# A change to a kernel

A Trainium2 kernel in raw Bass. Each change is traced through the code before it is run; then its result is given, and at the end why.

## The inputs

From the reference program:

~~~python
kernel_name = 'mk_adj_ffn_d2_adj_256_c34b57'
~~~

The reference program's inputs, by name, type and shape:

~~~text
x: float32 [3327, 256]
adj: float32 [3327, 3327]
L0_gnn_W: float32 [256, 256]
L0_ffn_Wg: float32 [8, 256]
L0_ffn_bg: float32 [8]
L0_ffn_W1: float32 [8, 1024, 256]
L0_ffn_b1: float32 [8, 1024]
L0_ffn_W2: float32 [8, 256, 1024]
L0_ffn_b2: float32 [8, 256]
L1_gnn_W: float32 [256, 256]
L1_gnn_b: float32 [256]
L1_ffn_ln_w: float32 [256]
L1_ffn_ln_b: float32 [256]
L1_ffn_W: float32 [256, 256]
L1_ffn_b: float32 [256]
~~~

## The kernel

This version passes the check below. Parts that the changes do not touch are left out, as marked.

~~~python
from contextlib import ExitStack
import concourse.bass as bass
from concourse import mybir
F32 = mybir.dt.float32
F32R = mybir.dt.float32r
U32 = mybir.dt.uint32
I32 = mybir.dt.int32
ALU = mybir.AluOpType
ACT = mybir.ActivationFunctionType
AX = mybir.AxisListType
P = 128
N = 3327
NT = (N + P - 1) // P
NPAD = NT * P
LAST = N - (NT - 1) * P
D = 256
KD = D // P
E = 8
# ... lines 19 to 22 left out
PT = 3
PANEL = PT * P
PANELS = NT // PT
LT = NT - PANELS * PT
LPANEL = LT * P
CT = 2
# ... lines 29 to 31 left out
TW = 256
REG = ((N + TW - 1) // TW + 1) * TW
TILES = (2 * N + E * (TW - 1)) // TW
# ... lines 35 to 40 stand in the diff
        self.ones = sb("ones", [P, P])
        self.negones = sb("negones", [P, P])
        self.before = sb("before", [P, P])
        self.valid = sb("valid", [P, P])
        self.mhalf = sb("mhalf", [P, NT])
# ... lines 46 to 58 stand in the diff
def tensors(nc, stack):
    def sb(name, shape, dt=F32):
        return stack.enter_context(nc.sbuf_tensor(name, shape, dt))
    def ps(name, shape, dt=F32):
        return stack.enter_context(nc.psum_tensor(name, shape, dt))
    return sb, ps
def semaphores(nc, stack, tag):
    held = []
    def clear():
        nc.clear_and_free_semaphores(held)
        nc.all_engine_barrier()
    stack.callback(clear)
    def sem(name):
        held.append(nc.alloc_semaphore(f"{tag}_{name}"))
        return held[-1]
    return sem
def constants_block(nc, g):
    with ExitStack() as ctx:
        sem = semaphores(nc, ctx, "const")
        filled = sem("filled")
        block = ctx.enter_context(nc.Block())
        @block.gpsimd
        def _(pool):
# ... lines 82 to 84 left out
            pool.memset(g.mhalf[:], -0.5).then_inc(filled, 1)
            pool.wait_ge(filled, 1)
            pool.affine_select(out=g.ident[:], in_=g.ident[:], compare_op=ALU.not_equal, fill=1.0, base=0,
                               pattern=[[-1, P]], channel_multiplier=1)
            pool.affine_select(out=g.before[:], in_=g.ones[:], compare_op=ALU.is_gt, fill=0.0, base=0,
                               pattern=[[1, P]], channel_multiplier=-1)
# ... lines 91 to 97 stand in the diff
        ring = sb("deg_ring", [P, CHUNKS, CW])
        part = sb("deg_part", [P, 3, PANEL])
        colsum = sb("deg_colsum", [P, NPAD])
# ... lines 101 to 104 left out
        rstd = sb("sup_rstd", [P, NT])
# ... lines 106 to 111 left out
        has = sb("sup_has", [P, NT])
        root = sb("sup_root", [P, NT])
# ... lines 114 to 119 stand in the diff
        parts_done = sem("parts_done")
        colsum_done = sem("colsum_done")
        dchain = sem("dchain")
        stats_done, norm_done = sem("stats_done"), sem("norm_done")
        pchain = sem("pchain")
        xn_done, tr_done, xnT_done, mm_done, sup_done = (sem(n) for n in ("xn", "tr", "xnT", "mm", "sup"))
        deg_mm, deg_done, dinv_done = (sem(n) for n in ("degmm", "deg", "dinv"))
        GROUPS = [(0, 4), (4, 8), (8, CHUNKS)]
        group_of = [next(k for k, (a, b) in enumerate(GROUPS) if a <= c < b) for c in range(CHUNKS)]
        block = ctx.enter_context(nc.Block())
        @block.sync
        def _(sp):
            sp.dma_start(g.x[:], x_in.rearrange("(t p) d -> p t d", p=P)).then_inc(x_loaded, 16)
            sp.dma_start(w[:], w0.rearrange("(k p) n -> p k n", p=P)).then_inc(w_loaded, 16)
            with sp.Fori(0, PANELS) as p:
                for c in range(CHUNKS):
                    if c in (a for a, _ in GROUPS):
                        sp.wait_ge(chunks_used, p * 3 + group_of[c] + 1)
                    sp.dma_start(ring[:, c, :], adjt[bass.ds((p * CHUNKS + c) * P, P), :]).then_inc(chunk_loaded[c], 16)
            for c in range(CHUNKS):
# ... lines 140 to 145 stand in the diff
            dve.sem_inc(chunks_used, 3)
            dve.sem_inc(colsum_done, 1)
            dve.wait_ge(x_loaded, 16)
            for t in range(NT):
                dve.bn_stats(stats[:, t, :], g.x[:, t, :]).then_inc(dchain, 1)
            chain.n = NT
            dve.wait_ge(dchain, NT)
            for t in range(NT):
# ... lines 154 to 159 stand in the diff
                        dve.wait_ge(colsum_done, p + 1)
# ... lines 161 to 163 left out
                    dve.tensor_reduce(part[:, k, :], blocks, AX.X, ALU.add).then_inc(chunks_used, 1)
# ... lines 165 to 174 left out
            dve.tensor_reduce(colsum[:, PANELS * PANEL:NPAD], part[:, :, 0:LPANEL].rearrange("p k i -> p i k"),
                              AX.X, ALU.add).then_inc(colsum_done, 1)
            dve.wait_ge(deg_mm, 1)
            chain(dve.tensor_scalar(deg[:], psD[:], 1.0, None, ALU.add))
            dve.tensor_scalar(has[:], deg[:], 0.0, None, ALU.is_gt)
            dve.tensor_scalar(degc[:], deg[:], 1e-30, None, ALU.max).then_inc(deg_done, 1)
            dve.wait_ge(dinv_done, 2)
            dve.tensor_tensor(g.dinv1[:], root[:], has[:], ALU.mult)
# ... lines 183 to 188 stand in the diff
            pool.tensor_scalar(negshift[:], shift[:], -1.0, 0.0, ALU.mult, ALU.add).then_inc(norm_done, 1)
            pool.wait_ge(deg_done, 1)
            pool.tensor_tensor(g.dinv0[:], deg[:], g.mhalf[:, 0:NT], ALU.pow).then_inc(dinv_done, 1)
            pool.tensor_tensor(root[:], degc[:], g.mhalf[:, 0:NT], ALU.pow).then_inc(dinv_done, 1)
# ... lines 193 to 209 left out
        def _(pe):
# ... lines 211 to 224 left out
            pe.wait_ge(colsum_done, PANELS + 2)
# ... lines 226 to 232 stand in the diff
        sh = sb(f"{tag}_sh", [P, NT, D], F32R)
# ... lines 234 to 241 left out
        stats = sb(f"{tag}_stats", [P, PT, 6])
        mv = sb(f"{tag}_mv", [P, PT, 2])
        veps = sb(f"{tag}_veps", [P, PT])
# ... lines 245 to 250 stand in the diff
        s_done, sh_done, sl_done = sem("s"), sem("sh"), sem("sl")
        hi_done, lo_done, mm_done = sem("hi"), sem("lo"), sem("mm")
        evicted, tr_done, add_done, act_done, x_done = (sem(n) for n in ("evicted", "tr", "add", "act", "x"))
# ... lines 254 to 259 stand in the diff
                panel(p, p)
            with eng.Fori(0, (PANELS - 2) // 2) as i:
                for m in (2, 3):
# ... lines 263 to 268 stand in the diff
            return (m * CHUNKS + c) % 2
        def rows(p, m):
# ... lines 271 to 280 stand in the diff
                        row = (p * CHUNKS + c) * P
                        src = adjt[row:row + P, :] if isinstance(p, int) else adjt[bass.ds(row, P), :]
# ... lines 283 to 289 stand in the diff
                act.wait_ge(s_done, c + 1)
                act.activation(sh[:, c * CT:(c + 1) * CT, :], s_row[:, c * CT:(c + 1) * CT, :],
                               ACT.Copy).then_inc(sh_done, 1)
            def evict(p, m):
                act.wait_ge(mm_done, p * CHUNKS)
                if m >= 2:
                    act.wait_ge(tr_done, p - 1)
                w = width(m - 1)
                for d in range(KD):
                    last = act.activation(out_t[:, d, 0:w], acc[(m - 1) % 2][d][:, 0:w], ACT.Copy)
                last.then_inc(evicted, 1)
            def scale(p, m):
                n, _ = rows(p, m)
                act.wait_ge(add_done, p)
                act.wait_ge(dscale_done, p)
                if m >= 2:
                    act.wait_ge(x_done, p - 1)
                for t in range(n):
                    last = act.activation(delta[:, t, :], plus_s[:, t, :], ACT.Relu if relu else ACT.Copy,
                                          scale=dscale[:, t:t + 1])
                last.then_inc(act_done, 1)
            def normalise(p, m):
# ... lines 312 to 322 stand in the diff
                for c in range(CHUNKS):
# ... lines 324 to 327 left out
                    act.activation(hi[:, parity(m, c), 0:w], raw[:, c, 0:w], ACT.Copy).then_inc(hi_done, 1)
                    if m == 0 and c + 1 < CHUNKS:
                        round_s(c + 1)
                    if m >= 1 and c == 1:
# ... lines 332 to 343 stand in the diff
            def scale_s(c):
                for t in range(c * CT, (c + 1) * CT):
                    if column_scale is None:
# ... lines 347 to 351 left out
            def rest_of_s(c):
                tiles = slice(c * CT, (c + 1) * CT)
# ... lines 354 to 356 left out
            def add_s(p, m):
                n, tiles = rows(p, m)
                if m >= 2:
                    dve.wait_ge(act_done, p - 1)
                dve.tensor_copy(dscale[:, 0:n], dinv[:, tiles]).then_inc(dscale_done, 1)
                dve.wait_ge(tr_done, p)
                if m == 1:
                    dve.wait_ge(s_done, CHUNKS)
                dve.tensor_tensor(plus_s[:, 0:n, :], psT[:, 0:n, 0:D], s_row[:, tiles, :], ALU.add).then_inc(add_done, 1)
            def add_to_x(p, m):
                n, tiles = rows(p, m)
                dve.wait_ge(act_done, p)
                dve.tensor_tensor(g.x[:, tiles, :], g.x[:, tiles, :], delta[:, 0:n, :], ALU.add).then_inc(x_done, 1)
# ... lines 370 to 379 left out
            def aggregate(p, m):
                n, _ = rows(p, m)
                if m >= 2:
                    dve.wait_ge(shift_done, p - 1)
                wait_apart(dve, st_done, p, passed)
# ... lines 385 to 390 stand in the diff
                    scale_s(1)
                    rest_of_s(0)
                for c in range(CHUNKS):
                    w = CT * width(m)
                    dve.wait_ge(hi_done, p * CHUNKS + (c + 1))
                    dve.tensor_tensor(lo[:, parity(m, c), 0:w], raw[:, c, 0:w],
                                      hi[:, parity(m, c), 0:w].bitcast(F32), ALU.subtract).then_inc(lo_done, 1)
# ... lines 398 to 401 left out
                    if m >= 1:
# ... lines 403 to 417 stand in the diff
                if m >= 2:
                    pool.wait_ge(hn_done, p - 1)
                pool.wait_ge(eps_done, p)
                pool.tensor_tensor(rstd[:, 0:n], veps[:, 0:n], g.mhalf[:, 0:n], ALU.pow).then_inc(rstd_done, 1)
                pool.wait_ge(rstd_done, p)
# ... lines 423 to 429 stand in the diff
                n, _ = rows(p, m)
# ... lines 431 to 440 stand in the diff
                    if m >= 2 and c == 0:
# ... lines 442 to 446 left out
                    for q in range(CT):
                        j = c * CT + q
                        cols = slice(q * w, (q + 1) * w)
                        for d in range(KD):
                            fs = slice(d * P, (d + 1) * P)
                            for k, (s, a) in enumerate(((sh, hi), (sh, lo), (sl, hi))):
# ... lines 453 to 643 stand in the diff
        sem = semaphores(nc, ctx, "moe")
        HALF = TW // P
# ... lines 646 to 655 left out
        meta = sb("moe_meta", [P, 2, HALF, 2], U32)
# ... lines 657 to 663 left out
        zero = sb("moe_zero", [(ROWS - NPAD) // 4, D])
# ... lines 665 to 689 left out
        passed = sem("passed")
        pairs = HB // 2
        DCH = NCH - len(POOL_CH)
        block = ctx.enter_context(nc.Block())
# ... lines 694 to 913 left out
        sb, ps = tensors(nc, ctx)
        sem = semaphores(nc, ctx, "std")
# ... lines 916 to 920 left out
        rstd = sb("std_rstd", [P, NT])
# ... lines 922 to 933 left out
        psT = [ps(f"std_psT{k}", [P, KD, P]) for k in range(2)]
# ... lines 935 to 940 left out
        dchain, stats_done, pchain, norm_done = sem("dchain"), sem("stats"), sem("pchain"), sem("norm")
        xn_done, tr_done, xnT_done, mm_done, z_done = (sem(n) for n in ("xn", "tr", "xnT", "mm", "z"))
        sum_done, mean_done, zc_done, sq_done, var_mm = (sem(n) for n in ("sum", "mean", "zc", "sq", "varmm"))
        var_done, root_done, diag_done, bc_done = (sem(n) for n in ("var", "root", "diag", "bc"))
        block = ctx.enter_context(nc.Block())
        FIRST = NT // 2
        @block.sync
        def _(sp):
            rows = x_rows[0:NPAD, :].rearrange("(t p) d -> p t d", p=P)
            sp.dma_start(g.x[:, 0:FIRST, :], rows[:, 0:FIRST, :]).then_inc(x_loaded[0], 16)
            sp.dma_start(g.x[:, FIRST:NT, :], rows[:, FIRST:NT, :]).then_inc(x_loaded[1], 16)
            sp.dma_start(w[:], w1.rearrange("(k p) n -> p k n", p=P)).then_inc(w_loaded, 16)
            sp.dma_start(b[:], b1).then_inc(w_loaded, 16)
# ... lines 954 to 985 left out
        def _(pool):
            chain = Chain(pool, pchain)
            pool.wait_ge(stats_done, 1)
            chain(pool.tensor_tensor(rstd[:], veps[:], g.mhalf[:, 0:NT], ALU.pow))
            chain(pool.tensor_tensor(shift[:], mv[:, :, 0], rstd[:], ALU.mult))
            pool.tensor_scalar(negshift[:], shift[:], -1.0, 0.0, ALU.mult, ALU.add).then_inc(norm_done, 1)
            pool.wait_ge(var_done, 1)
            pool.tensor_tensor(std[:], var[:], half[:], ALU.pow).then_inc(root_done, 1)
# ... lines 994 to 1048 left out
def steps_block(nc, g, wt_in, lw_in, lb_in, b_in, h0, out):
    with ExitStack() as ctx:
        sb, ps = tensors(nc, ctx)
        sem = semaphores(nc, ctx, "ffn")
        Q = 2
        G = NT // Q
        W = Q * D
        BODY = 4
        R = 4
# ... lines 1058 to 1074 left out
        rstd = sb("ffn_rstd", [P, NT])
# ... lines 1076 to 1079 left out
        psT = [ps(f"ffn_psT{k}", [P, Q * KD, P]) for k in range(R)]
        psH = [ps(f"ffn_psH{k}", [P, W]) for k in range(R)]
        psW = psT[0][:, 0:Q, :]
        loaded, wprep, delta_done, w_ready = sem("loaded"), sem("wprep"), sem("delta"), sem("w_ready")
# ... lines 1084 to 1088 left out
        summed, stored = sem("summed"), sem("stored")
        passed = sem("passed")
# ... lines 1091 to 1093 left out
        block = ctx.enter_context(nc.Block())
        def run(eng, slot):
            for n in range(2 * G):
                slot(n, n, lambda k: k // 2)
            with eng.Fori(0, (STEPS - 2) // BODY) as i:
                for k in range(BODY * G):
                    slot(i * (BODY * G) + (2 * G + k), 2 * G + k, lambda m: i * (BODY * G // 2) + m // 2)
            for n in range(STEPS * G, END + NORM):
                slot(n, n, lambda k: k // 2)
# ... lines 1103 to 1271 left out
def two_layer_graph_network(nc, x, adjt, adjl, w0, wg, bg, wall, eb1, eb2, w1, b1, ffw, lw, lb, fb, out):
    xn_rows = nc.dram_tensor("xn_rows", (ROWS, D), F32, kind="Internal").ap()
    x_rows = nc.dram_tensor("x_rows", (ROWS, D), F32, kind="Internal").ap()
    table = nc.dram_tensor("slot_table", (SLOTS, 2), U32, kind="Internal").ap()
    with ExitStack() as ctx:
        sb, _ = tensors(nc, ctx)
        g = Shared(sb)
        sched = sb("sched", [1, 2, TILES + 1], I32)
        constants_block(nc, g)
# ... lines 1281 to 1290 stand in the diff
            s_row = sb1("l1_s", [P, NT, D])
            h0 = sb1("l1_h0", [P, NT, D])
            column_scale = sb1("l1_column_scale", [P, D])
# ... lines 1294 to 1327 left out
~~~

## The check

Each version is built for the chip and then run in the instruction-level simulator with its race detector on. The run must end, and the outputs must be finite and agree with the reference within bounds. A version can fail by a data race, a semaphore race, a deadlock, NaN or inf, wrong values, a read of memory that it has not written, or a refusal by the build. The simulator fills memory that was never written with NaN and refuses most reads of bytes that still belong to an earlier tile. The race detector takes semaphore waits and drains, with what follows from them, as order. Queue order serves between TensorE's matmuls and transposes, except in the row-tile case below; on another engine it does not order a compute instruction's write after an earlier compute instruction's read, whatever the distance. It also counts as data races, when nothing orders them, two engines on one PSUM bank and 32-partition quadrant, reads included; two matmuls from different row tiles of one tiling mode into one bank and quadrant; and two Pool instructions in which different Q7 cores both read or both write the same 16 partitions, the cores being counted from each operand's start partition. A wait on an engine's compute instruction covers its earlier compute instructions. Most reads of SBUF or PSUM bytes last written under another tensor's name are refused, padding included.

## Change 1, to the kernel above

~~~diff
--- before.py
+++ after.py
@@ -35,6 +35,7 @@
 SLOTS = E * REG + (TILES + 1) * TW
 ROWS = NPAD + TW
 KMAX = (N + TW - 1) // TW
+INITP = SLOTS // (2 * TW)
 class Shared:
     def __init__(self, sb):
         self.ident = sb("ident", [P, P])
@@ -46,13 +47,31 @@
         self.dinv0 = sb("dinv0", [P, NT])
         self.dinv1 = sb("dinv1", [P, NT])
         self.x = sb("x", [P, NT, D])
+class Routing:
+    def __init__(self, sb, wg, bg, xn_rows, x_rows, table, sched):
+        self.wg, self.bg, self.xn_rows, self.x_rows, self.table, self.sched = wg, bg, xn_rows, x_rows, table, sched
+        self.wg_sb = sb("rt_wg", [P, KD, E])
+        self.bg_sb = sb("rt_bg", [1, E])
+        self.rev_i = sb("rt_rev_i", [P, E], I32)
+        self.rev = sb("rt_rev", [P, E])
+        self.reg_i = sb("rt_reg_i", [P, E], I32)
+        self.reg = sb("rt_reg", [P, E])
+        self.k_i = sb("rt_k_i", [P, KMAX], I32)
+        self.kf = sb("rt_k", [P, KMAX])
+        self.t_i = sb("rt_t_i", [P, TILES + 1], I32)
+        self.tf = sb("rt_t", [P, TILES + 1])
+        self.token = sb("rt_token", [P, NT], U32)
+        self.free = sb("rt_free", [P, PT + 1, E])
 class Chain:
-    def __init__(self, eng, sem):
-        self.eng, self.sem, self.n = eng, sem, 0
+    def __init__(self, eng, sem, passed=None):
+        self.eng, self.sem, self.n, self.passed = eng, sem, 0, passed
     def __call__(self, ins):
-        self.n += 1
+        self.n = self.n + 1
         ins.then_inc(self.sem, 1)
-        self.eng.wait_ge(self.sem, self.n)
+        if self.passed is None:
+            self.eng.wait_ge(self.sem, self.n)
+        else:
+            wait_apart(self.eng, self.sem, self.n, self.passed)
 def wait_apart(eng, sem, value, passed):
     eng.wait_ge(sem, value)
     eng.sem_inc(passed, 1)
@@ -91,7 +110,7 @@
             pool.affine_select(out=g.valid[:], in_=g.ones[:], compare_op=ALU.is_ge, fill=0.0, base=LAST - 1,
                                pattern=[[0, P]], channel_multiplier=-1).then_inc(filled, 1)
             pool.wait_ge(filled, 2)
-def support_block(nc, g, x_in, w0, adjt, adjl, sp_):
+def support_block(nc, g, x_in, w0, adjt, adjl, sp_, route):
     with ExitStack() as ctx:
         sb, ps = tensors(nc, ctx)
         sem = semaphores(nc, ctx, "sup")
@@ -114,6 +133,9 @@
         psT = [ps(f"sup_psT{k}", [P, KD, P]) for k in range(2)]
         psS = [ps(f"sup_psS{k}", [P, D]) for k in range(2)]
         psD = ps("sup_psD", [P, NT])
+        init = sb("rt_init", [INITP, 2, TW, 2], U32)
+        zero = sb("rt_zero", [P, TW // P, D])
+        filled, stored = sem("filled"), sem("stored")
         x_loaded, w_loaded = sem("x_loaded"), sem("w_loaded")
         chunk_loaded = [sem(f"chunk{c}") for c in range(CHUNKS)]
         chunks_used = sem("chunks_used")
@@ -140,6 +162,13 @@
                 if c in (a for a, _ in GROUPS):
                     sp.wait_ge(chunks_used, PANELS * 3 + group_of[c] + 1)
                 sp.dma_start(ring[:, c, 0:LCW], adjl[c * P:(c + 1) * P, :]).then_inc(chunk_loaded[c], 16)
+            sp.wait_ge(filled, 2)
+            sp.dma_start(route.xn_rows[NPAD:ROWS, :].rearrange("(t p) d -> p t d", p=P), zero[:]).then_inc(stored, 16)
+            sp.dma_start(route.table.rearrange("(p m) c -> p m c", p=INITP),
+                         init[:].rearrange("p a m c -> p (a m) c")).then_inc(stored, 16)
+            sp.dma_start(route.wg_sb[:], route.wg.rearrange("(k p) e -> p k e", p=P)).then_inc(stored, 16)
+            sp.dma_start(route.bg_sb[:], route.bg).then_inc(stored, 16)
+            sp.wait_ge(stored, 64)
         @block.vector
         def _(dve):
             chain = Chain(dve, dchain)
@@ -154,6 +183,12 @@
                 last = dve.bn_aggr(mv[:, t, :], stats[:, t, :])
             chain(last)
             dve.tensor_scalar(veps[:], mv[:, :, 1], LN_EPS, None, ALU.add).then_inc(stats_done, 1)
+            dve.wait_ge(filled, 1)
+            dve.tensor_copy(route.rev[:], route.rev_i[:])
+            dve.tensor_copy(route.reg[:], route.reg_i[:])
+            dve.tensor_copy(route.free[:, 0, :], route.reg_i[:])
+            dve.tensor_copy(route.kf[:], route.k_i[:])
+            dve.tensor_copy(route.tf[:], route.t_i[:])
             with dve.Fori(0, PANELS) as p:
                 for k, (a, b) in enumerate(GROUPS):
                     if k == 0:
@@ -183,6 +218,14 @@
         @block.gpsimd
         def _(pool):
             chain = Chain(pool, pchain)
+            pool.iota(route.rev_i[:], [[-1, E]], base=E, channel_multiplier=0)
+            pool.iota(route.reg_i[:], [[REG, E]], base=0, channel_multiplier=0)
+            pool.iota(route.k_i[:], [[TW, KMAX]], base=0, channel_multiplier=0)
+            pool.iota(route.t_i[:], [[1, TILES + 1]], base=0, channel_multiplier=0).then_inc(filled, 1)
+            pool.iota(route.token[:], [[P, NT]], base=0, channel_multiplier=1)
+            pool.iota(init[:, :, :, 0], [[0, 2], [1, TW]], base=NPAD, channel_multiplier=0)
+            pool.memset(init[:, :, :, 1], 0)
+            pool.memset(zero[:], 0.0).then_inc(filled, 1)
             pool.wait_ge(stats_done, 1)
             chain(pool.tensor_tensor(rstd[:], veps[:], g.mhalf[:, 0:NT], ALU.pow))
             chain(pool.tensor_tensor(shift[:], mv[:, :, 0], rstd[:], ALU.mult))
@@ -226,7 +269,7 @@
             for t in range(NT):
                 last = pe.matmul(psD[:, t:t + 1], colsum[:, t * P:(t + 1) * P], g.ones[:, 0:1], start=True, stop=True)
             last.then_inc(deg_mm, 1)
-def graph_block(nc, g, tag, adjt, adjl, s_row, dinv, column_scale, relu, hn):
+def graph_block(nc, g, tag, adjt, adjl, s_row, dinv, column_scale, relu, hn, route=None):
     with ExitStack() as ctx:
         sb, ps = tensors(nc, ctx)
         sem = semaphores(nc, ctx, tag)
@@ -245,6 +288,29 @@
         rstd = sb(f"{tag}_rstd", [P, PT])
         mr = sb(f"{tag}_mr", [P, PT])
         shift = sb(f"{tag}_shift", [P, PT])
+        if route:
+            n2 = [P, PT]
+            hn = sb("rt_hn", [P, 2, PT, D])
+            hT = sb("rt_hT", [P, PT, D])
+            sc = sb("rt_scores", [P, PT, E])
+            sc2 = sb("rt_scores2", [P, PT, E])
+            best = [sb(f"rt_best{k}", n2) for k in range(2)]
+            first_one = [sb(f"rt_first{k}", n2) for k in range(2)]
+            hot = [sb(f"rt_hot{k}", [P, PT, E]) for k in range(2)]
+            work = [sb(f"rt_work{k}", [P, PT, E]) for k in range(2)]
+            chosen = sb("rt_chosen", [P, PT, E])
+            diff = sb("rt_diff", n2)
+            ex = sb("rt_ex", n2)
+            ex1 = sb("rt_ex1", n2)
+            pos = sb("rt_pos", [P, PT, E])
+            slot_f = [sb(f"rt_slotf{k}", n2) for k in range(2)]
+            slot = [sb(f"rt_slot{k}", n2, U32) for k in range(2)]
+            prob = [sb(f"rt_prob{k}", n2) for k in range(2)]
+            meta = sb("rt_meta", [P, 2, PT, 2], U32)
+            psR = ps("rt_psR", [P, 3, PT * E])
+            hback, hT_done, gate_done, chosen_done = sem("hback"), sem("hT"), sem("gate"), sem("chosen")
+            exp_in, exp_out, rank_done, slots_done = sem("exp_in"), sem("exp_out"), sem("rank"), sem("slots")
+            dchain, stored, scattered = sem("dchain"), sem("stored"), sem("scattered")
         acc = [[ps(f"{tag}_acc{b}{d}", [P, PANEL]) for d in range(KD)] for b in range(2)]
         psT = ps(f"{tag}_psT", [P, PT, 512])
         chunk_loaded = [sem(f"chunk{c}") for c in range(CHUNKS)]
@@ -254,6 +320,7 @@
         dscale_done, st_done, aggr_done, hn_done = sem("dscale"), sem("stats"), sem("aggr"), sem("hn")
         eps_done, rstd_done, mr_done, shift_done = sem("eps"), sem("rstd"), sem("mr"), sem("shift")
         passed = sem("passed")
+        LINKS = 12 + 3 + 1 + PT + 1 + 4
         block = ctx.enter_context(nc.Block())
         def run(eng, panel, finish):
             for p in range(2):
@@ -263,6 +330,8 @@
                     panel(i * 2 + m, m)
             panel(PANELS, PANELS)
             finish(PANELS + 1, PANELS + 1)
+            if route:
+                finish(PANELS + 2, PANELS + 2)
         def width(m):
             return PANEL if m < PANELS else LPANEL
         def parity(m, c):
@@ -271,10 +340,28 @@
             n = PT if m <= PANELS else LT
             first = (p - 1) * PT
             return n, (slice(first, first + n) if isinstance(p, int) else bass.ds(first, n))
+        def routed(m):
+            return 0 if m < 2 else PT if m <= PANELS + 1 else LT
         @block.sync
         def _(sp):
+            def store(p, m):
+                n = routed(m)
+                if not route or not n:
+                    return
+                first = (p - 2) * PT
+                tiles = slice(first, first + n) if isinstance(p, int) else bass.ds(first, n)
+                rows_of = slice(first * P, (first + n) * P) if isinstance(p, int) else bass.ds(first * P, n * P)
+                sp.wait_ge(hn_done, p - 1)
+                for to, rows_ in ((route.xn_rows, hn[:, m % 2, 0:n, :]), (route.x_rows, g.x[:, tiles, :])):
+                    sp.dma_start(to[rows_of, :].rearrange("(t p) d -> p t d", p=P), rows_).then_inc(stored, 16)
+            def finish(p, m):
+                store(p, m)
+                if route and m == PANELS + 2:
+                    sp.wait_ge(stored, 32 * (PANELS + 1))
             def panel(p, m):
                 for c in range(CHUNKS):
+                    if c == 4:
+                        store(p, m)
                     if m >= 1:
                         sp.wait_ge(lo_done, p * CHUNKS + (c + 1 - CHUNKS))
                     if m < PANELS:
@@ -283,7 +370,7 @@
                     else:
                         src = adjl[c * P:(c + 1) * P, :]
                     sp.dma_start(raw[:, c, 0:CT * width(m)], src).then_inc(chunk_loaded[c], 16)
-            run(sp, panel, lambda p, m: None)
+            run(sp, panel, finish)
         @block.scalar
         def _(act):
             def round_s(c):
@@ -312,11 +399,25 @@
                 n, _ = rows(p, m)
                 first = (p - 1) * PT
                 act.wait_ge(shift_done, p)
+                if route and m >= 3:
+                    act.wait_ge(stored, (p - 2) * 32)
+                    act.wait_ge(hback, p - 2)
                 for t in range(n):
                     tile = slice(first + t, first + t + 1) if isinstance(p, int) else bass.ds(first + t, 1)
-                    last = act.activation(hn[:, tile, :], g.x[:, tile, :], ACT.Identity, scale=rstd[:, t:t + 1],
+                    to = hn[:, (m - 1) % 2, t:t + 1, :] if route else hn[:, tile, :]
+                    last = act.activation(to, g.x[:, tile, :], ACT.Identity, scale=rstd[:, t:t + 1],
                                           bias=shift[:, t:t + 1])
                 last.then_inc(hn_done, 1)
+            def copy_turned(p, m):
+                n = routed(m)
+                act.wait_ge(hback, p - 1)
+                if m >= 3:
+                    act.wait_ge(gate_done, p - 2)
+                act.activation(hT[:, 0:n, :], psT[:, 0:n, D:2 * D], ACT.Copy).then_inc(hT_done, 1)
+            def exponent(p, m):
+                n = routed(m)
+                act.wait_ge(exp_in, p - 1)
+                act.activation(ex[:, 0:n], diff[:, 0:n], ACT.Exp).then_inc(exp_out, 1)
             def panel(p, m):
                 if m == 0:
                     round_s(0)
@@ -332,12 +433,21 @@
                         evict(p, m)
                     if m >= 1 and c == 6:
                         scale(p, m)
+                    if route and m >= 2 and c == 2:
+                        copy_turned(p, m)
+                    if route and m >= 2 and c == 8:
+                        exponent(p, m)
                 if m >= 1:
                     normalise(p, m)
             def finish(p, m):
-                evict(p, m)
-                scale(p, m)
-                normalise(p, m)
+                if m == PANELS + 1:
+                    evict(p, m)
+                if route:
+                    copy_turned(p, m)
+                    exponent(p, m)
+                if m == PANELS + 1:
+                    scale(p, m)
+                    normalise(p, m)
             run(act, panel, finish)
         @block.vector
         def _(dve):
@@ -385,6 +495,96 @@
                 for t in range(n):
                     last = dve.bn_aggr(mv[:, t, :], stats[:, t, :])
                 last.then_inc(aggr_done, 1)
+            def chain_from(p, k):
+                c = Chain(dve, dchain, passed)
+                c.n = (p - 2) * LINKS + k
+                return c
+            def choose(p, m):
+                n = routed(m)
+                bc = [P, n, E]
+                revb = route.rev[:].unsqueeze(1).broadcast_to(bc)
+                wait_apart(dve, gate_done, p - 1, passed)
+                if m >= 3:
+                    wait_apart(dve, scattered, (p - 2) * (2 * PT * 16), passed)
+                chain = chain_from(p, 0)
+                chain(dve.tensor_copy(sc[:, 0:n, :], psR[:, 0, 0:n * E].rearrange("p (t e) -> p t e", e=E)))
+                for k, s in enumerate((sc, sc2)):
+                    chain(dve.tensor_reduce(best[k][:, 0:n], s[:, 0:n, :], AX.X, ALU.max))
+                    chain(dve.tensor_tensor(work[0][:, 0:n, :], s[:, 0:n, :],
+                                            best[k][:, 0:n].unsqueeze(2).broadcast_to(bc), ALU.is_equal))
+                    chain(dve.tensor_tensor(work[1][:, 0:n, :], work[0][:, 0:n, :], revb, ALU.mult))
+                    chain(dve.tensor_reduce(first_one[k][:, 0:n], work[1][:, 0:n, :], AX.X, ALU.max))
+                    chain(dve.tensor_tensor(hot[k][:, 0:n, :], revb,
+                                            first_one[k][:, 0:n].unsqueeze(2).broadcast_to(bc), ALU.is_equal))
+                    if k == 0:
+                        chain(dve.scalar_tensor_tensor(out=sc2[:, 0:n, :], in0=hot[0][:, 0:n, :], scalar=-3.0e38,
+                                                       in1=sc[:, 0:n, :], op0=ALU.mult, op1=ALU.add))
+                dve.tensor_tensor(diff[:, 0:n], best[1][:, 0:n], best[0][:, 0:n], ALU.subtract).then_inc(exp_in, 1)
+                if m < PANELS + 2:
+                    dve.tensor_tensor(chosen[:, 0:n, :], hot[0][:, 0:n, :], hot[1][:, 0:n, :],
+                                      ALU.add).then_inc(chosen_done, 1)
+                else:
+                    chain(dve.tensor_tensor(chosen[:, 0:n, :], hot[0][:, 0:n, :], hot[1][:, 0:n, :], ALU.add))
+                    dve.tensor_scalar(chosen[:, n - 1, :], chosen[:, n - 1, :], g.valid[:, 0:1], None,
+                                      ALU.mult).then_inc(chosen_done, 1)
+            def give_slots(p, m):
+                n = routed(m)
+                first = (p - 2) * PT
+                tiles = slice(first, first + n) if isinstance(p, int) else bass.ds(first, n)
+                chain = chain_from(p, 12)
+                free = route.free
+                wait_apart(dve, exp_out, p - 1, passed)
+                chain(dve.tensor_scalar(ex1[:, 0:n], ex[:, 0:n], 1.0, None, ALU.add))
+                chain(dve.reciprocal(prob[0][:, 0:n], ex1[:, 0:n]))
+                chain(dve.tensor_tensor(prob[1][:, 0:n], ex[:, 0:n], prob[0][:, 0:n], ALU.mult))
+                for k in range(2):
+                    dve.tensor_copy(meta[:, k, 0:n, 0], route.token[:, tiles])
+                    dve.tensor_copy(meta[:, k, 0:n, 1].bitcast(F32), prob[k][:, 0:n])
+                wait_apart(dve, rank_done, p - 1, passed)
+                if m >= 3:
+                    chain(dve.tensor_copy(free[:, 0, :], free[:, PT, :]))
+                else:
+                    chain.n = chain.n + 1
+                    dve.sem_inc(dchain, 1)
+                for t in range(n):
+                    chain(dve.tensor_tensor(free[:, t + 1, :], free[:, t, :], psR[:, 2, t * E:(t + 1) * E], ALU.add))
+                chain(dve.tensor_tensor(pos[:, 0:n, :], free[:, 0:n, :],
+                                        psR[:, 1, 0:n * E].rearrange("p (t e) -> p t e", e=E), ALU.add))
+                for k in range(2):
+                    chain(dve.tensor_tensor(work[k][:, 0:n, :], hot[k][:, 0:n, :], pos[:, 0:n, :], ALU.mult))
+                    chain(dve.tensor_reduce(slot_f[k][:, 0:n], work[k][:, 0:n, :], AX.X, ALU.add))
+                    last = dve.tensor_copy(slot[k][:, 0:n], slot_f[k][:, 0:n])
+                last.then_inc(slots_done, 1)
+            def schedule():
+                chain = chain_from(PANELS + 3, 0)
+                count = sb("rt_count", [P, E])
+                cmp = sb("rt_cmp", [P, E, KMAX])
+                ntl = sb("rt_ntl", [P, E])
+                cum = sb("rt_cum", [P, E])
+                tb = [P, TILES + 1, E]
+                le = sb("rt_le", tb)
+                le2 = sb("rt_le2", tb)
+                eidx = sb("rt_eidx", [P, TILES + 1])
+                first_t = sb("rt_first_t", [P, TILES + 1])
+                rowf = [sb(f"rt_rowf{k}", [P, TILES + 1]) for k in range(4)]
+                chain(dve.tensor_tensor(count[:], route.free[:, LT, :], route.reg[:], ALU.subtract))
+                bc = [P, E, KMAX]
+                chain(dve.tensor_tensor(cmp[:], count[:].unsqueeze(2).broadcast_to(bc),
+                                        route.kf[:].unsqueeze(1).broadcast_to(bc), ALU.is_gt))
+                chain(dve.tensor_reduce(ntl[:], cmp[:], AX.X, ALU.add))
+                chain(dve.tensor_tensor_scan(cum[:], g.ones[:, 0:E], ntl[:], 0.0, ALU.mult, ALU.add))
+                chain(dve.tensor_tensor(le[:], cum[:].unsqueeze(1).broadcast_to(tb),
+                                        route.tf[:].unsqueeze(2).broadcast_to(tb), ALU.is_le))
+                dve.tensor_reduce(eidx[:], le[:], AX.X, ALU.add)
+                chain(dve.tensor_tensor(le2[:], le[:], ntl[:].unsqueeze(1).broadcast_to(tb), ALU.mult))
+                chain(dve.tensor_reduce(first_t[:], le2[:], AX.X, ALU.add))
+                chain(dve.tensor_tensor(rowf[0][:], route.tf[:], first_t[:], ALU.subtract))
+                chain(dve.tensor_scalar(rowf[1][:], rowf[0][:], float(TW), None, ALU.mult))
+                dve.tensor_scalar(rowf[3][:], eidx[:], float(E - 1), None, ALU.min)
+                chain(dve.scalar_tensor_tensor(out=rowf[2][:], in0=eidx[:], scalar=float(REG), in1=rowf[1][:],
+                                               op0=ALU.mult, op1=ALU.add))
+                dve.tensor_copy(route.sched[:, 0, :], rowf[2][0:1, :])
+                dve.tensor_copy(route.sched[:, 1, :], rowf[3][0:1, :])
             def panel(p, m):
                 if m == 0:
                     scale_s(0)
@@ -403,15 +603,27 @@
                         stage = {4: add_s, 8: add_to_x, 9: statistics, 10: aggregate}.get(c)
                         if stage:
                             stage(p, m)
+                    if route and m >= 2 and c == 6:
+                        choose(p, m)
+                    if route and m >= 2 and c == 11:
+                        give_slots(p, m)
             def finish(p, m):
-                for stage in (add_s, add_to_x, statistics, aggregate):
-                    stage(p, m)
+                if m == PANELS + 1:
+                    add_s(p, m)
+                if route:
+                    choose(p, m)
+                if m == PANELS + 1:
+                    add_to_x(p, m)
+                    statistics(p, m)
+                    aggregate(p, m)
+                if route:
+                    give_slots(p, m)
+                if m == PANELS + 2:
+                    schedule()
             run(dve, panel, finish)
         @block.gpsimd
         def _(pool):
             def scale_and_shift(p, m):
-                if m == 0:
-                    return
                 n, _ = rows(p, m)
                 wait_apart(pool, aggr_done, p, passed)
                 pool.tensor_scalar(veps[:, 0:n], mv[:, 0:n, 1], 1.0, LN_EPS, ALU.mult, ALU.add).then_inc(eps_done, 1)
@@ -423,7 +635,23 @@
                 pool.tensor_tensor(mr[:, 0:n], mv[:, 0:n, 0], rstd[:, 0:n], ALU.mult).then_inc(mr_done, 1)
                 wait_apart(pool, mr_done, p, passed)
                 pool.tensor_scalar(shift[:, 0:n], mr[:, 0:n], -1.0, 0.0, ALU.mult, ALU.add).then_inc(shift_done, 1)
-            run(pool, scale_and_shift, scale_and_shift)
+            def scatter(p, m):
+                n = routed(m)
+                wait_apart(pool, slots_done, p - 1, passed)
+                for t in range(n):
+                    rows_ = LAST if m == PANELS + 2 and t == n - 1 else P
+                    for k in range(2):
+                        pool.indirect_dma_start(route.table,
+                                                bass.IndirectOffsetOnAxis(ap=slot[k][0:rows_, t:t + 1], axis=0),
+                                                meta[0:rows_, k, t, :], None).then_inc(scattered, 16)
+            def panel(p, m):
+                if 1 <= m <= PANELS + 1:
+                    scale_and_shift(p, m)
+                if route and m >= 2:
+                    scatter(p, m)
+                if route and m == PANELS + 2:
+                    pool.wait_ge(scattered, 2 * NT * 16)
+            run(pool, panel, panel)
         @block.tensor
         def _(pe):
             def turn_back(p, m):
@@ -431,10 +659,46 @@
                 pe.wait_ge(evicted, p)
                 if m >= 2:
                     pe.wait_ge(add_done, p - 1)
+                    if route:
+                        pe.wait_ge(hT_done, p - 1)
                 for t in range(n):
                     for d in range(KD):
                         last = pe.transpose(psT[:, t, d * P:(d + 1) * P], out_t[:, d, t * P:(t + 1) * P], g.ident[:])
                 last.then_inc(tr_done, 1)
+            def turn_normed(p, m):
+                pe.wait_ge(hn_done, p - 1)
+                pe.wait_ge(add_done, p - 1)
+                for t in range(routed(m)):
+                    for k in range(KD):
+                        last = pe.transpose(psT[:, t, D + k * P:D + (k + 1) * P], hn[:, m % 2, t, k * P:(k + 1) * P],
+                                            g.ident[:])
+                last.then_inc(hback, 1)
+            def gate(p, m):
+                pe.wait_ge(hT_done, p - 1)
+                if m >= 3:
+                    pe.wait_ge(slots_done, p - 2)
+                for t in range(routed(m)):
+                    to = psR[:, 0, t * E:(t + 1) * E]
+                    for k in range(KD):
+                        pe.matmul(to, hT[:, t, k * P:(k + 1) * P], route.wg_sb[:, k, :], start=(k == 0), stop=False)
+                    last = pe.matmul(to, g.ones[0:1, :], route.bg_sb[0:1, :], start=False, stop=True)
+                last.then_inc(gate_done, 1)
+            def rank(p, m):
+                n = routed(m)
+                flat = chosen[:, 0:n, :].rearrange("p t e -> p (t e)")
+                pe.wait_ge(chosen_done, p - 1)
+                pe.matmul(psR[:, 1, 0:n * E], g.before[:], flat, start=True, stop=True)
+                pe.matmul(psR[:, 2, 0:n * E], g.ones[:], flat, start=True, stop=True).then_inc(rank_done, 1)
+            def finish(p, m):
+                if m == PANELS + 1:
+                    if route:
+                        turn_normed(p, m)
+                    turn_back(p, m)
+                elif route:
+                    turn_normed(p, m)
+                if route:
+                    gate(p, m)
+                    rank(p, m)
             def panel(p, m):
                 w = width(m)
                 for c in range(CHUNKS):
@@ -453,191 +717,15 @@
                                 last = pe.matmul(acc[m % 2][d][:, 0:w], s[:, j, fs], a[:, b, cols],
                                                  start=(j == 0 and k == 0), stop=(j == NT - 1 and k == 2))
                     last.then_inc(mm_done, 1)
+                    if route and m >= 2 and c == 1:
+                        turn_normed(p, m)
                     if m >= 1 and c == 3:
                         turn_back(p, m)
-            run(pe, panel, turn_back)
-def routing_block(nc, g, wg, bg, hn, xn_rows, x_rows, table, sched):
-    with ExitStack() as ctx:
-        sb, ps = tensors(nc, ctx)
-        sem = semaphores(nc, ctx, "route")
-        wg_sb = sb("rt_wg", [P, KD, E])
-        bg_sb = sb("rt_bg", [1, E])
-        zero = sb("rt_zero", [P, TW // P, D])
-        hT = sb("rt_hT", [P, 2, KD, P])
-        sc = sb("rt_scores", [P, NT, E])
-        rev_i = sb("rt_rev_i", [P, E], I32)
-        rev = sb("rt_rev", [P, E])
-        reg_i = sb("rt_reg_i", [P, E], I32)
-        reg = sb("rt_reg", [P, E])
-        k_i = sb("rt_k_i", [P, KMAX], I32)
-        kf = sb("rt_k", [P, KMAX])
-        t_i = sb("rt_t_i", [P, TILES + 1], I32)
-        tf = sb("rt_t", [P, TILES + 1])
-        keep = sb("rt_keep", [P, E, NT])
-        best = [sb(f"rt_best{k}", [P, NT]) for k in range(2)]
-        first = [sb(f"rt_first{k}", [P, NT]) for k in range(2)]
-        hot = [sb(f"rt_hot{k}", [P, NT, E]) for k in range(2)]
-        work = sb("rt_work", [P, NT, E])
-        sc2 = sb("rt_scores2", [P, NT, E])
-        mask = sb("rt_mask", [P, NT, E])
-        diff = sb("rt_diff", [P, NT])
-        ex = sb("rt_ex", [P, NT])
-        ex1 = sb("rt_ex1", [P, NT])
-        prob = [sb(f"rt_prob{k}", [P, NT]) for k in range(2)]
-        tot = sb("rt_tot", [P, E, NT])
-        incl = sb("rt_incl", [P, E, NT])
-        base = sb("rt_base", [P, E, NT])
-        base2 = sb("rt_base2", [P, E, NT])
-        pos = sb("rt_pos", [P, NT, E])
-        slot_f = [sb(f"rt_slotf{k}", [P, NT]) for k in range(2)]
-        slot = [sb(f"rt_slot{k}", [P, NT], U32) for k in range(2)]
-        meta = sb("rt_meta", [P, 2, NT, 2], U32)
-        init = sb("rt_init", [P, SLOTS // P, 2], U32)
-        initf = sb("rt_initf", [P, SLOTS // P])
-        ntl = sb("rt_ntl", [P, E])
-        cmp = sb("rt_cmp", [P, E, KMAX])
-        cum = sb("rt_cum", [P, E])
-        le = sb("rt_le", [P, TILES + 1, E])
-        le2 = sb("rt_le2", [P, TILES + 1, E])
-        eidx = sb("rt_eidx", [P, TILES + 1])
-        first_t = sb("rt_first_t", [P, TILES + 1])
-        rowf = sb("rt_rowf", [P, TILES + 1])
-        rowf2 = sb("rt_rowf2", [P, TILES + 1])
-        psT = [ps(f"rt_psT{k}", [P, KD, P]) for k in range(2)]
-        psG = ps("rt_psG", [P, NT, E])
-        psR = ps("rt_psR", [P, NT * E])
-        psC = ps("rt_psC", [P, NT * E])
-        loaded, iotas, init_done = sem("loaded"), sem("iotas"), sem("init")
-        zero_done, tr_done, hT_done, gate_done = sem("zero"), sem("tr"), sem("hT"), sem("gate")
-        dchain, exp_in, exp_out, mask_done, rank_done = (sem(n) for n in ("dchain", "exp_in", "exp_out", "mask", "rank"))
-        slots_done, sched_done, stored, scattered = (sem(n) for n in ("slots", "sched", "stored", "scattered"))
-        block = ctx.enter_context(nc.Block())
-        @block.sync
-        def _(sp):
-            sp.dma_start(wg_sb[:], wg.rearrange("(k p) e -> p k e", p=P)).then_inc(loaded, 16)
-            sp.dma_start(bg_sb[:], bg).then_inc(loaded, 16)
-            sp.dma_start(xn_rows[0:NPAD, :].rearrange("(t p) d -> p t d", p=P), hn[:]).then_inc(stored, 16)
-            sp.dma_start(x_rows[0:NPAD, :].rearrange("(t p) d -> p t d", p=P), g.x[:]).then_inc(stored, 16)
-            sp.wait_ge(zero_done, 1)
-            sp.dma_start(xn_rows[NPAD:ROWS, :].rearrange("(t p) d -> p t d", p=P), zero[:]).then_inc(stored, 16)
-            sp.wait_ge(init_done, 1)
-            sp.dma_start(table.rearrange("(p m) c -> p m c", p=P), init[:]).then_inc(stored, 16)
-            sp.wait_ge(stored, 64)
-        @block.gpsimd
-        def _(pool):
-            pool.memset(zero[:], 0.0).then_inc(zero_done, 1)
-            pool.iota(rev_i[:], [[-1, E]], base=E, channel_multiplier=0)
-            pool.iota(reg_i[:], [[REG, E]], base=0, channel_multiplier=0)
-            pool.iota(k_i[:], [[TW, KMAX]], base=0, channel_multiplier=0)
-            pool.iota(t_i[:], [[1, TILES + 1]], base=0, channel_multiplier=0)
-            pool.iota(meta[:, :, :, 0], [[0, 2], [P, NT]], base=0, channel_multiplier=1)
-            pool.memset(keep[:], 1.0)
-            pool.iota(init[:, :, 0], [[1, SLOTS // P]], base=0, channel_multiplier=SLOTS // P)
-            pool.memset(init[:, :, 1], 0).then_inc(iotas, 1)
-            pool.wait_ge(iotas, 1)
-            pool.memset(keep[:, :, 0:1], 0.0).then_inc(iotas, 1)
-            pool.wait_ge(slots_done, 1)
-            pool.wait_ge(stored, 64)
-            for t in range(NT):
-                rows = P if t < NT - 1 else LAST
-                for k in range(2):
-                    pool.indirect_dma_start(table, bass.IndirectOffsetOnAxis(ap=slot[k][0:rows, t:t + 1], axis=0),
-                                            meta[0:rows, k, t, :], None).then_inc(scattered, 16)
-            pool.wait_ge(scattered, 16 * 2 * NT)
-        @block.scalar
-        def _(act):
-            for t in range(NT):
-                act.wait_ge(tr_done, t + 1)
-                if t >= 2:
-                    act.wait_ge(gate_done, t - 1)
-                act.activation(hT[:, t % 2], psT[t % 2][:], ACT.Copy).then_inc(hT_done, 1)
-            act.wait_ge(exp_in, 1)
-            act.activation(ex[:], diff[:], ACT.Exp).then_inc(exp_out, 1)
-        @block.tensor
-        def _(pe):
-            pe.wait_ge(loaded, 32)
-            for t in range(NT + 1):
-                if t < NT:
-                    if t >= 2:
-                        pe.wait_ge(hT_done, t - 1)
-                    for k in range(KD):
-                        last = pe.transpose(psT[t % 2][:, k, :], hn[:, t, k * P:(k + 1) * P], g.ident[:])
-                    last.then_inc(tr_done, 1)
-                if t >= 1:
-                    u = t - 1
-                    pe.wait_ge(hT_done, u + 1)
-                    for k in range(KD):
-                        pe.matmul(psG[:, u, :], hT[:, u % 2, k, :], wg_sb[:, k, :], start=(k == 0), stop=False)
-                    pe.matmul(psG[:, u, :], g.ones[0:1, :], bg_sb[0:1, :], start=False, stop=True).then_inc(gate_done, 1)
-            pe.wait_ge(mask_done, 1)
-            flat = mask[:].rearrange("p t e -> p (t e)")
-            pe.matmul(psR[:], g.before[:], flat, start=True, stop=True)
-            pe.matmul(psC[:], g.ones[:], flat, start=True, stop=True).then_inc(rank_done, 1)
-        @block.vector
-        def _(dve):
-            chain = Chain(dve, dchain)
-            dve.wait_ge(iotas, 2)
-            chain(dve.tensor_scalar(init[:, :, 0], init[:, :, 0], TW - 1, None, ALU.bitwise_and))
-            chain(dve.tensor_scalar(initf[:], init[:, :, 0], float(NPAD), None, ALU.add))
-            dve.tensor_copy(init[:, :, 0], initf[:]).then_inc(init_done, 1)
-            dve.tensor_copy(rev[:], rev_i[:])
-            dve.tensor_copy(reg[:], reg_i[:])
-            dve.tensor_copy(kf[:], k_i[:])
-            dve.tensor_copy(tf[:], t_i[:])
-            dve.wait_ge(gate_done, NT)
-            chain(dve.tensor_copy(sc[:], psG[:]))
-            bc = [P, NT, E]
-            scores = [sc, sc2]
-            revb = rev[:].unsqueeze(1).broadcast_to(bc)
-            for k in range(2):
-                s = scores[k]
-                chain(dve.tensor_reduce(best[k][:], s[:], AX.X, ALU.max))
-                chain(dve.tensor_tensor(work[:], s[:], best[k][:].unsqueeze(2).broadcast_to(bc), ALU.is_equal))
-                chain(dve.tensor_tensor(work[:], work[:], revb, ALU.mult))
-                chain(dve.tensor_reduce(first[k][:], work[:], AX.X, ALU.max))
-                chain(dve.tensor_tensor(hot[k][:], revb, first[k][:].unsqueeze(2).broadcast_to(bc), ALU.is_equal))
-                if k == 0:
-                    chain(dve.scalar_tensor_tensor(out=sc2[:], in0=hot[0][:], scalar=-3.0e38, in1=sc[:],
-                                                   op0=ALU.mult, op1=ALU.add))
-            dve.tensor_tensor(diff[:], best[1][:], best[0][:], ALU.subtract).then_inc(exp_in, 1)
-            chain(dve.tensor_tensor(mask[:], hot[0][:], hot[1][:], ALU.add))
-            dve.tensor_scalar(mask[:, NT - 1, :], mask[:, NT - 1, :], g.valid[:, 0:1], None, ALU.mult).then_inc(mask_done, 1)
-            dve.wait_ge(exp_out, 1)
-            chain(dve.tensor_scalar(ex1[:], ex[:], 1.0, None, ALU.add))
-            chain(dve.reciprocal(prob[0][:], ex1[:]))
-            chain(dve.tensor_tensor(prob[1][:], ex[:], prob[0][:], ALU.mult))
-            for k in range(2):
-                dve.tensor_copy(meta[:, k, :, 1].bitcast(F32), prob[k][:])
-            dve.wait_ge(rank_done, 1)
-            chain(dve.tensor_copy(tot[:], psC[:].rearrange("p (t e) -> p e t", e=E)))
-            chain(dve.tensor_tensor_scan(incl[:].rearrange("p e t -> p (e t)"), keep[:].rearrange("p e t -> p (e t)"),
-                                         tot[:].rearrange("p e t -> p (e t)"), 0.0, ALU.mult, ALU.add))
-            chain(dve.tensor_tensor(base[:], incl[:], tot[:], ALU.subtract))
-            chain(dve.tensor_tensor(base2[:], base[:], reg[:].unsqueeze(2).broadcast_to([P, E, NT]), ALU.add))
-            chain(dve.tensor_tensor(pos[:], psR[:].rearrange("p (t e) -> p t e", e=E),
-                                    base2[:].rearrange("p e t -> p t e"), ALU.add))
-            for k in range(2):
-                chain(dve.tensor_tensor(work[:], hot[k][:], pos[:], ALU.mult))
-                chain(dve.tensor_reduce(slot_f[k][:], work[:], AX.X, ALU.add))
-                last = dve.tensor_copy(slot[k][:], slot_f[k][:])
-            last.then_inc(slots_done, 1)
-            counts = incl[:, :, NT - 1:NT].broadcast_to([P, E, KMAX])
-            chain(dve.tensor_tensor(cmp[:], counts, kf[:].unsqueeze(1).broadcast_to([P, E, KMAX]), ALU.is_gt))
-            chain(dve.tensor_reduce(ntl[:], cmp[:], AX.X, ALU.add))
-            chain(dve.tensor_tensor_scan(cum[:], g.ones[:, 0:E], ntl[:], 0.0, ALU.mult, ALU.add))
-            tb = [P, TILES + 1, E]
-            chain(dve.tensor_tensor(le[:], cum[:].unsqueeze(1).broadcast_to(tb),
-                                    tf[:].unsqueeze(2).broadcast_to(tb), ALU.is_le))
-            chain(dve.tensor_reduce(eidx[:], le[:], AX.X, ALU.add))
-            chain(dve.tensor_tensor(le2[:], le[:], ntl[:].unsqueeze(1).broadcast_to(tb), ALU.mult))
-            chain(dve.tensor_reduce(first_t[:], le2[:], AX.X, ALU.add))
-            chain(dve.tensor_tensor(rowf[:], tf[:], first_t[:], ALU.subtract))
-            chain(dve.tensor_scalar(rowf2[:], rowf[:], float(TW), None, ALU.mult))
-            chain(dve.scalar_tensor_tensor(out=rowf[:], in0=eidx[:], scalar=float(REG), in1=rowf2[:],
-                                           op0=ALU.mult, op1=ALU.add))
-            dve.tensor_copy(sched[:, 0, :], rowf[0:1, :])
-            chain(dve.tensor_scalar(first_t[:], eidx[:], float(E - 1), None, ALU.min))
-            dve.tensor_copy(sched[:, 1, :], first_t[0:1, :])
+                    if route and m >= 2 and c == 4:
+                        gate(p, m)
+                    if route and m >= 2 and c == 8:
+                        rank(p, m)
+            run(pe, panel, finish)
 def experts_block(nc, g, wall, b1, b2, xn_rows, x_rows, table, sched):
     with ExitStack() as ctx:
         sb, ps = tensors(nc, ctx)
@@ -1281,10 +1369,9 @@
         with ExitStack() as layer0:
             sb0, _ = tensors(nc, layer0)
             s_row = sb0("l0_s", [P, NT, D])
-            hn = sb0("l0_hn", [P, NT, D])
-            support_block(nc, g, x, w0, adjt, adjl, s_row)
-            graph_block(nc, g, "g0", adjt, adjl, s_row, g.dinv0, None, True, hn)
-            routing_block(nc, g, wg, bg, hn, xn_rows, x_rows, table, sched)
+            route = Routing(sb0, wg, bg, xn_rows, x_rows, table, sched)
+            support_block(nc, g, x, w0, adjt, adjl, s_row, route)
+            graph_block(nc, g, "g0", adjt, adjl, s_row, g.dinv0, None, True, None, route)
         experts_block(nc, g, wall, eb1, eb2, xn_rows, x_rows, table, sched)
         with ExitStack() as layer1:
             sb1, _ = tensors(nc, layer1)
~~~

### Trace

1. Diff hunks in order.
- `INITP`, `class Routing`: routing constants move to `sb0` tensors; `free` is `[P, 4, 8]`.
- `Chain` gains `passed` and can use `wait_apart`.
- `support_block`: `init` `[INITP,2,256,2]`, `zero`, semaphores `filled` and `stored`; Pool iotas, DVE copies and four SP DMAs.
- `graph_block`: new tensors, two-slot `hn`, `psR`, new semaphores, `LINKS`, an extra `finish(PANELS + 2)`.
- SP `store`; ACT `normalise`, `copy_turned`, `exponent`; DVE `choose`, `give_slots`, `schedule`; Pool `scatter`; PE `turn_normed`, `gate`, `rank`.
- `routing_block` and the full `l0_hn` are removed.

2. Sizes. N=3327 gives NT=26, LAST=127, PANELS=8, LT=2. The 26 tiles at CT=2 make 13 chunks. KMAX=13, REG=14·256=3584, TILES=8694//256=33. SLOTS=28672+34·256=37376 and INITP=73, with 73·512=37376 exactly. The init DMA covers the table: each 256-entry row is NPAD+0..255, from `[[0, 2], [1, TW]]`. That closes coverage.

3. Support block. Does DVE read the iotas early? `dve.wait_ge(filled, 1)` stands on the fourth iota, which covers the earlier ones. SP waits `filled` 2, after both memsets and the init iota. `sp.wait_ge(stored, 64)` is the total of all four DMAs, so no subset can meet it. `free[:, 0, :]` is written before any read. Closed.

4. PSUM in the graph block. `acc` takes four banks at 1536 bytes each, `psT` three, and `psR` (288 bytes) one: eight in all. Can `turn_normed` at psT columns D:2D collide with `add_s` on columns 0:D of the same bank? It waits `add_done` p-1. `copy_turned` waits `hback` p-1, and `turn_back` waits `hT_done` p-1 before it writes. DVE then waits `tr_done` p. These accesses are ordered at p=2, at p=7 and in the finish.

5. `psR`. `gate` rows are read by `choose` after `gate_done`; `rank` waits `chosen_done`, and `give_slots` waits `rank_done`. Each gate group is closed before the next start, so the bank-wide bit clear that the Trainium skill's PSUM page describes spoils nothing. Row 0 data survives `rank`, since only bits are cleared.

6. The loop. `run` emits p=0,1, then `with eng.Fori(0, (PANELS - 2) // 2)` with `for m in (2, 3)` and `panel(i * 2 + m, m)`. The m=2 body therefore serves p=2, 4 and 6, and the m=3 body serves p=3, 5 and 7. Every new `if m >= 3` is false at p=4 and p=6. What does each guard hide?
- `gate`, `slots_done` p-2: at p=4 PE chunks 0 to 4 need DVE `lo_done` increments issued after `give_slots(3)`. Covered.
- `copy_turned`, `gate_done`: `hback` 3 comes after `gate(3)` on PE. Covered.
- `normalise`, `stored` and `choose`, `scattered`: these order DMAs and need their own look.

7. `scattered`. `scatter(3)` reads `slot` and `meta` by six DMAs. `choose(3)` waits 96, only panel 2's count. At p=4 no wait exists, and `give_slots(4)` executes `dve.tensor_copy(meta[:, k, 0:n, 0], ...)`. Does anything else order it? Pool waits `scattered` only at m=10, and nobody else waits it before `choose(5)` at 288. The DMA reads of panel 3 and the writes of panel 4 are unordered: a data race at panel 4, chunk 11.

8. `free`. At p=4 and p=6 `chain(dve.tensor_copy(free[:, 0, :], free[:, PT, :]))` is not emitted either. Panel 4 starts from the same base as panel 3 and gives colliding slots. Values would be wrong, but only a completed run shows that.

9. `stored` in `normalise`. SP issues `store(2)` (two DMAs, +32) at panel 2 chunk 4 after `hn_done` 1. It issues `store(3)` (+32) at panel 3 chunk 4 after `hn_done` 2, which ACT gives at the end of panel 2. Nothing between them waits `stored`. ACT at the end of panel 3 has `act.wait_ge(stored, (p - 2) * 32)`, threshold 32, meant for `store(2)`. Can `store(3)` contribute? Its release needs only `hn_done` 2, which precedes this ACT wait, so its DMAs may be in flight or finished there. Does the SP queue make 32 mean `store(2)`? The Trainium skill's DMA page says completion is not FIFO per issuing engine, and that two DMAs in flight sharing one semaphore can satisfy a wait by mixing completions. So 32 can be met by parts of both: a semaphore race at panel 3. `hback` 1 on the next line orders only PE.

10. The same place at p=4: the guard drops the wait altogether. `normalise(4)` writes `hn` slot (2-1)%2=1, which `store(3)` reads as slot 3%2=1. This is a second data race, at the end of panel 4.

11. Are `scattered` waits mixed in the same way? At `choose(3)` only panel 2's six DMAs can have been issued, since `scatter(3)` needs `slots_done` from `give_slots(3)`. 96 is the full total. Closed for panel 3, so nothing on that path precedes step 9.

12. Chain counts. `choose` has 1+6+5=12 links and `give_slots` 3+1+PT+1+4=12, so `LINKS`=24. At m=10 `choose` adds one (13), yet `give_slots` starts from 12. Its first wait, 192+13=205, is already met, so the reciprocal can read `ex1` early. With LT=2 the total is again 13+11=24, and `schedule` starts at the right 216. This fault is late.

13. Deadlock. In panel p, PE at chunk 1 needs `hn_done` p-1, ACT at 2 needs `hback`, PE at 4 needs `hT_done`. DVE at 6 needs `gate_done`, ACT at 8 `exp_in`, PE at 8 `chosen_done`, DVE at 11 `rank_done` and `exp_out`. SP's store at chunk 4 needs only the previous panel's `normalise`. In finish(9) ACT runs `exponent` before `scale`, and DVE runs `choose` before `add_to_x`. No cycle appears.

14. Build rules. Pool touches no PSUM, the indirect DMAs are issued from Pool, and PSUM outputs are fp32. The lone `l0_hn` (26 KiB) is gone against smaller growth. No refusal is seen.

15. Ranking. The ambiguous `stored` wait at panel 3 comes first. The missing `scattered` and `stored` waits of the m=2 body follow at panel 4, then the lost carry of `free`, then the chain offset at panel 10. The forecast is a semaphore race on `stored`; a data race at panel 4 is the nearest alternative if the checker takes one queue's completions as ordered.

Verdict before the run: it fails with a semaphore race (chance of passing: 2 in 100).

### Result

The version failed with a data race.

~~~text
RaceCondition: Single-core race (core 0)
WRITE(rt_meta) without proper synchronization with prior op READ(rt_meta) that updates g0_scattered to 112, but this WRITE only waited on g0_scattered >= 96 since its last clear or decrement (144 increments before that are not counted). The prior op is SDMA packets on SWDGE queue 0 (qPoolDynamic) engines 0,1,2,3,4,5,6,7,8,9,10,11,12,13,14,15 (#6 on engine 0).
Prior Instruction I-2774 :  PL DMACopy out=[dt.uint32@slot_table_set:[[2, 37376], [1, 2]]] in=[dt.uint32@rt_meta_set:[[12, 128], [1, 2]], dt.uint32@rt_slot0_set:[[3, 128], [1, 1]], R[Pool_last_index_2772]] queue=qPoolDynamic mode=Copy oob_is_err=True cce_op=AluOpType.bypass single_packet=False ant_dge_precooked=False  update:S[g0_scattered]+=16
Current Instruction I-2038 : DVE TensorCopy out=[dt.uint32@rt_meta_set:[[12, 128], [2, 3]]] in=[dt.uint32@rt_token_set:R[DVE_tmp_2043][[26, 128], [1, 3]]] 
~~~

## Trying a fix

Step 7 found it. `g0_scattered` 112 is panel 3's first scatter DMA, reading `rt_meta` and `rt_slot0`; the DVE TensorCopy from `rt_token` is panel 4's `meta` write. The only wait covering scatters is `choose(3)`'s 96; the m=2 body has none. Steps 8, 9, 10 and 12 are mended too.

~~~diff
--- before.py
+++ after.py
@@ -187,5 +187,5 @@
             dve.tensor_copy(route.rev[:], route.rev_i[:])
             dve.tensor_copy(route.reg[:], route.reg_i[:])
-            dve.tensor_copy(route.free[:, 0, :], route.reg_i[:])
+            dve.tensor_copy(route.free[:, PT, :], route.reg_i[:])
             dve.tensor_copy(route.kf[:], route.k_i[:])
             dve.tensor_copy(route.tf[:], route.t_i[:])
@@ -311,5 +311,6 @@
             hback, hT_done, gate_done, chosen_done = sem("hback"), sem("hT"), sem("gate"), sem("chosen")
             exp_in, exp_out, rank_done, slots_done = sem("exp_in"), sem("exp_out"), sem("rank"), sem("slots")
-            dchain, stored, scattered = sem("dchain"), sem("stored"), sem("scattered")
+            dchain, scattered = sem("dchain"), sem("scattered")
+            stored = [sem(f"stored{k}") for k in range(2)]
         acc = [[ps(f"{tag}_acc{b}{d}", [P, PANEL]) for d in range(KD)] for b in range(2)]
         psT = ps(f"{tag}_psT", [P, PT, 512])
@@ -354,9 +355,10 @@
                 sp.wait_ge(hn_done, p - 1)
                 for to, rows_ in ((route.xn_rows, hn[:, m % 2, 0:n, :]), (route.x_rows, g.x[:, tiles, :])):
-                    sp.dma_start(to[rows_of, :].rearrange("(t p) d -> p t d", p=P), rows_).then_inc(stored, 16)
+                    sp.dma_start(to[rows_of, :].rearrange("(t p) d -> p t d", p=P), rows_).then_inc(stored[m % 2], 16)
             def finish(p, m):
                 store(p, m)
                 if route and m == PANELS + 2:
-                    sp.wait_ge(stored, 32 * (PANELS + 1))
+                    for k in range(2):
+                        sp.wait_ge(stored[k], 16 * (PANELS + 2 - 2 * k))
             def panel(p, m):
                 for c in range(CHUNKS):
@@ -400,6 +402,7 @@
                 first = (p - 1) * PT
                 act.wait_ge(shift_done, p)
+                if route and m >= 2:
+                    act.wait_ge(stored[(m - 1) % 2], (p - 2 + m % 2) * 16)
                 if route and m >= 3:
-                    act.wait_ge(stored, (p - 2) * 32)
                     act.wait_ge(hback, p - 2)
                 for t in range(n):
@@ -412,6 +415,5 @@
                 n = routed(m)
                 act.wait_ge(hback, p - 1)
-                if m >= 3:
-                    act.wait_ge(gate_done, p - 2)
+                act.wait_ge(gate_done, p - 2)
                 act.activation(hT[:, 0:n, :], psT[:, 0:n, D:2 * D], ACT.Copy).then_inc(hT_done, 1)
             def exponent(p, m):
@@ -505,6 +507,5 @@
                 revb = route.rev[:].unsqueeze(1).broadcast_to(bc)
                 wait_apart(dve, gate_done, p - 1, passed)
-                if m >= 3:
-                    wait_apart(dve, scattered, (p - 2) * (2 * PT * 16), passed)
+                wait_apart(dve, scattered, (p - 2) * (2 * PT * 16), passed)
                 chain = chain_from(p, 0)
                 chain(dve.tensor_copy(sc[:, 0:n, :], psR[:, 0, 0:n * E].rearrange("p (t e) -> p t e", e=E)))
@@ -532,5 +533,5 @@
                 first = (p - 2) * PT
                 tiles = slice(first, first + n) if isinstance(p, int) else bass.ds(first, n)
-                chain = chain_from(p, 12)
+                chain = chain_from(p, 13 if m == PANELS + 2 else 12)
                 free = route.free
                 wait_apart(dve, exp_out, p - 1, passed)
@@ -542,9 +543,5 @@
                     dve.tensor_copy(meta[:, k, 0:n, 1].bitcast(F32), prob[k][:, 0:n])
                 wait_apart(dve, rank_done, p - 1, passed)
-                if m >= 3:
-                    chain(dve.tensor_copy(free[:, 0, :], free[:, PT, :]))
-                else:
-                    chain.n = chain.n + 1
-                    dve.sem_inc(dchain, 1)
+                chain(dve.tensor_copy(free[:, 0, :], free[:, PT, :]))
                 for t in range(n):
                     chain(dve.tensor_tensor(free[:, t + 1, :], free[:, t, :], psR[:, 2, t * E:(t + 1) * E], ALU.add))
@@ -676,6 +673,5 @@
             def gate(p, m):
                 pe.wait_ge(hT_done, p - 1)
-                if m >= 3:
-                    pe.wait_ge(slots_done, p - 2)
+                pe.wait_ge(slots_done, p - 2)
                 for t in range(routed(m)):
                     to = psR[:, 0, t * E:(t + 1) * E]
~~~

At p=4 `choose` now waits `scattered` 192, all of panels 2 and 3, before `meta` changes; at p=2 the new waits ask for 0. Two `stored` semaphores keep one store in flight on each, ending at 160 and 128. `free` starts in row `PT` and is carried every panel, keeping 24 links; panel 10 starts at 13. The risks are one more semaphore, a wait for 0 on a register value, and a left-out line. A pass is likelier than not. Chance of passing: 77 in 100.

The patched version passed the check.

The run confirms the patch as a whole; it was not run on a chip. It cures the race without narrowing the change: scatters still overlap the next panel up to `choose`. "The only wait covering scatters is `choose(3)`'s 96" holds only up to panel 4: `choose(5)` and Pool's end wait too. The split of `stored` and the unguarded `gate_done` and `slots_done` waits were not tested alone and may be unneeded.

## Why change 1 failed

The rule is that, with no drain between, a DMA's reads are known to be finished only through a completion semaphore: its own, or that of a later DMA queued behind it on every engine and queue that it uses. It follows from the Trainium skill's DMA page. Before panel 4's write to `meta`, DVE had neither for panel 3's scatters. Before the change `routing_block` held `meta` for all 26 tiles, wrote each element once and scattered after `slots_done`, so nothing was overwritten and no such wait was needed. Reusing one panel's buffer brought in the need.

A chip has no such order either. Overwritten metadata is possible there, though nearly a panel of slack makes it likely rare; not run.

The trace in hindsight. Step 7 found the reported pair. Step 9 outranked it, likely wrongly. It applied the warning about two DMAs sharing a semaphore without checking whether `store(2)` could still be in flight at `store(3)`.

SP issues `store(2)` before the panel 2 chunk 4 load, and `store(3)` waits `hn_done` 2, which ACT gives after its chunks of panel 2. ACT's wait on those loads is likely in lines left out. These transfers span 128 partitions, so they likely use all 16 engines. The DMA page says that a semaphore write lands only after that engine's earlier writes, across its queues, so the load's full count likely implies that `store(2)` had finished. The first run, which got as far as panel 4, reported no semaphore race on `stored`.

The same argument likely closes step 10, though the wait it names was indeed missing. The patched version gives odd and even panels their own `stored` semaphore, so it does not rest on this argument.

Steps 8 and 12 name real faults by the code, though the first run did not report them. The patched version starts `free` in row `PT` and copies it every panel, and starts `give_slots` from 13 links at panel 10. It passes with both repairs; neither was tried alone.

To carry over. When a loop body stands for several trips, evaluate each `if m >= 3` guard at every trip it serves. Before calling a shared DMA semaphore ambiguous, check what must have completed before the later DMA is issued, including loads queued behind the earlier one.
